# A change to a kernel

A Trainium2 kernel in Tile. Each change is traced through the code before it is run; then its result is given, and at the end why.

## The inputs

The reference program's inputs, by name, type and shape:

~~~text
x: float32 [8, 2048, 64]
adj: int32 [2048, 2048]
L0_gnn_W: float32 [64, 64]
L0_gnn_a: float32 [128, 1]
L0_gnn_node_weights: float32 [2048]
L0_gnn_node_bias: float32 [2048]
L0_gnn_ln_gamma: float32 [64]
L0_gnn_ln_beta: float32 [64]
L1_gnn_w0: float32 [1, 1]
L1_gnn_b0: float32 [1]
L1_gnn_wa: float32 [64]
L1_gnn_ba: float32 [64]
L2_gnn_W_self: float32 [64, 64]
L2_gnn_b_self: float32 [64]
L2_gnn_W_neigh: float32 [64, 64]
L2_gnn_b_neigh: float32 [64]
L2_gnn_ln_gamma: float32 [64]
L2_gnn_ln_beta: float32 [64]
L3_gnn_Wh: float32 [4, 64, 64]
L3_gnn_bh: float32 [4, 64]
L3_gnn_Wo: float32 [64, 256]
L3_gnn_bo: float32 [64]
L3_gnn_gamma: float32 [64]
L3_gnn_beta: float32 [64]
~~~

## The kernel

This version passes the check below. Parts that the changes do not touch are left out, as marked.

~~~python
from contextlib import ExitStack
import concourse.bass as bass
import concourse.tile as tile
from concourse import mybir
from concourse.masks import make_identity
from concourse._compat import with_exitstack
F32 = mybir.dt.float32
BF16 = mybir.dt.bfloat16
F16 = mybir.dt.float16
FP8 = mybir.dt.float8e4
I32 = mybir.dt.int32
U32 = mybir.dt.uint32
AF = mybir.ActivationFunctionType
ALU = mybir.AluOpType
AX = mybir.AxisListType
PSUM = bass.MemoryType.PSUM
P = 128
EPS = 1e-5
NEG = -(2.0**100)
LIFT = 60.0
LEVEL = 15.0
S_MAX = 60.0
RSQRT = float(0x5F3759DF)
@with_exitstack
def kernel_body(ctx: ExitStack, tc: tile.TileContext, ins: dict, out: bass.AP):
    nc = tc.nc
    x, adj = ins["x"], ins["adj"]
    B, N, D = x.shape
    NT = N // P
    BD = B * D
    NP = B // 2
    CW = 512
    NCH = N // CW
    TPC = CW // P
    HN = ins["L3_gnn_Wh"].shape[0]
    GN = 64
    GB = 32
    NG = P // GN
    GS = 5
    GE = GS * P
    SL = 24
    WINDOWS = [(0, 20), (10, 32), (20, 44), (32, 54), (44, 64)]
    def blocks_of(s):
        a, b = WINDOWS[s]
        return [(k, max(a, k * GB), min(b, (k + 1) * GB)) for k in range(GN // GB) if a < (k + 1) * GB and b > k * GB]
    FIRST_OF = [min(s for s in range(GS) if any(x[0] == k for x in blocks_of(s))) for k in range(GN // GB)]
    LAST_OF = [max(s for s in range(GS) if any(x[0] == k for x in blocks_of(s))) for k in range(GN // GB)]
    TOGETHER = ((0, 3), (1, 4), (2,))
    QS = [(s, x[0]) for s in range(GS) for x in blocks_of(s)]
    NQ = len(QS)
    MID = GS // 2
    FROM = [QS.index((s, WINDOWS[s][0] // GB)) * GB + WINDOWS[s][0] % GB for s in range(GS)]
    def node_block(g, k):
        return slice(g * GN + k * GB, g * GN + (k + 1) * GB)
    const = ctx.enter_context(tc.tile_pool(name="const", bufs=1))
    ident = const.tile([P, P], F32, name="ident")
# ... lines 57 to 67 left out
    def over(v, shape):
        for _ in shape[1:-1]:
            v = v.unsqueeze(1)
        return v.to_broadcast(shape)
# ... lines 72 to 80 left out
        pt = psp.tile([P, NP, P], F32, name="pt")
# ... lines 82 to 124 left out
    X = main.tile([P, NT, B, D], F32, name="X")
    deg = main.tile([P, NT], F32, name="deg")
    own_edge = main.tile([P, NT], F32, name="own_edge")
    listed = main.tile([P, NT], F32, name="listed")
    offs = main.tile([P, NT], F32, name="offs")
    ends = main.tile([P, NT], F32, name="ends")
    room = main.tile([P, 2], F32, name="room")
    SelT = main.tile([P, NT, GE], FP8, name="SelT")
    Sel = main.tile([P, NT, NG, NQ, GB], FP8, name="Sel")
    src = main.tile([P, NT, GS, NG], U32, name="src")
    bounds = main.tile([P, 3], F32, name="bounds")
    group = main.tile([P, NG], F16, name="group")
# ... lines 137 to 162 left out
        at = ap_.tile([P, N], I32, name="at", bufs=3)
# ... lines 164 to 210 left out
        held = []
# ... lines 212 to 248 left out
    before = aw.tile([P, P], F32, name="before")
    nc.gpsimd.iota(before, pattern=[[1, P]], base=0, channel_multiplier=-1, allow_small_or_imprecise_dtypes=True)
# ... lines 251 to 272 left out
    for it in range(NT):
        at = ats.pop(it) if it in ats else load(it)
        nc.scalar.dma_start(X[:, it], x[:, it * P:(it + 1) * P, :].rearrange("b p d -> p b d"))
        key = ap_.tile([P, N], F16, name="key")
        nc.vector.scalar_tensor_tensor(key, at, 0, from_end, op0=ALU.is_gt, op1=ALU.mult)
        on = ap_.tile([P, N], BF16, name="on")
        nc.scalar.activation(on, key, AF.Sign, accum_out=deg[:, it:it + 1])
        for c in range(NCH if it < DENSE else 0):
            pt = aps.tile([P, TPC, P], F32, name="pt")
# ... lines 282 to 332 left out
        nc.vector.tensor_scalar(at_, at_, float(N), None, op0=ALU.min)
# ... lines 334 to 337 left out
    wk = l0.enter_context(tc.tile_pool(name="l0k", bufs=2))
    ps_e = l0.enter_context(tc.tile_pool(name="l0pse", bufs=2, space=PSUM))
    ps_o = l0.enter_context(tc.tile_pool(name="l0pso", bufs=3, space=PSUM))
    ps_w = l0.enter_context(tc.tile_pool(name="l0psw", bufs=1, space=PSUM))
    held, zs, stats = {}, {}, {}
    def fetch(it):
        hs = wk.tile([P, GS * NG, B, D], F32, name="hs")
# ... lines 345 to 357 left out
        held[it] = hs, self_, pe
    def weights(it):
        hs, self_, pe = held[it]
# ... lines 361 to 366 left out
        held[it] = hs, self_, w, wm
    def weigh(it):
        hs, self_, w, wm = held[it]
        po = ps_o.tile([P, BD], F32, name="po")
        pd = ps_w.tile([P, B], F32, name="pd")
# ... lines 372 to 384 left out
        held[it] = po, pd
    def divide(it):
        po, pd = held.pop(it)
        rd = wk.tile([P, B], F32, name="rd")
        nc.vector.reciprocal(rd, pd)
        z = zs[it] = po.rearrange("p (b d) -> p b d", d=D)
        for b in range(B):
            nc.scalar.activation(z[:, b], z[:, b], AF.Copy, scale=rd[:, b:b + 1])
# ... lines 393 to 400 left out
        zs[it] = z, e
# ... lines 402 to 409 left out
        own = slice(it % 2 * B, it % 2 * B + B)
# ... lines 411 to 434 left out
    with ExitStack() as l1:
        wp = l1.enter_context(tc.tile_pool(name="l1w", bufs=1))
        wk = l1.enter_context(tc.tile_pool(name="l1k", bufs=2))
        pa = l1.enter_context(tc.tile_pool(name="l1pa", bufs=8, space=PSUM))
        HB = B // 2
# ... lines 440 to 452 left out
        R = wp.tile([P, NT, 3, 2, 2, HB * D], BF16, name="R")
# ... lines 454 to 472 left out
                rest = pw.tile([P, 2 * BD], F32, name="rest")
# ... lines 474 to 487 left out
                rec = wk.tile([P, HB * D], F32, name="rec")
# ... lines 489 to 497 left out
        with tc.tile_pool(name="l1r", bufs=2) as pw:
# ... lines 499 to 505 left out
        for it in range(FIRST):
            finish(it, sums[it])
        gk = l1.enter_context(tc.tile_pool(name="l1g", bufs=8))
# ... lines 509 to 537 left out
        for k, (it, jt) in enumerate(steps):
# ... lines 539 to 551 left out
    f3w = fast.enter_context(tc.tile_pool(name="f3w", bufs=1))
    recs = f3w.tile([P, NT, B], F32, name="recs")
    last_recs = f3w.tile([P, HN, B], F32, name="last_recs")
    RD = 2 * HN * NP
    recT = f3w.tile([RD, P], F32, name="recT")
    few = f3w.tile([RD, NT], F32, name="few")
# ... lines 558 to 560 left out
    def misc(shape):
        return ps_m.tile(shape, F32, name="pm")
# ... lines 563 to 566 left out
    mean_row = f3w.tile([P, P], F32, name="mean_row")
    nc.vector.memset(mean_row, 1.0 / (B * P))
    shift = f3w.tile([P, 1], F32, name="shift")
    keep = f3w.tile([P, 2], F32, name="keep")
# ... lines 571 to 575 left out
    def turn_nodes(it):
# ... lines 577 to 585 left out
    def load_weights(h):
# ... lines 587 to 590 left out
        for k in range(2):
            half = slice(k * D, (k + 1) * D)
# ... lines 593 to 595 left out
    def prepare(h):
        wb, ob = blocks[h]
        for k in range(2):
            half = slice(k * D, (k + 1) * D)
# ... lines 600 to 615 left out
    def set_shifts():
        pm = misc([P, HN])
        nc.tensor.matmul(pm, mean_row, self_sc, start=True, stop=True)
# ... lines 619 to 623 left out
    with ExitStack() as l2:
        wp = l2.enter_context(tc.tile_pool(name="l2w", bufs=1))
        wk = l2.enter_context(tc.tile_pool(name="l2k", bufs=2))
# ... lines 627 to 640 left out
        nc.vector.tensor_scalar(r_deg, deg, 1.0, None, op0=ALU.max)
# ... lines 642 to 647 left out
        with ExitStack() as turned:
            tk = turned.enter_context(tc.tile_pool(name="l2t", bufs=2))
            ps = turned.enter_context(tc.tile_pool(name="l2ps", bufs=2, space=PSUM))
            pa = turned.enter_context(tc.tile_pool(name="l2py", bufs=2, space=PSUM))
            for t in turns:
                xT = tk.tile([P, NP, P], F32, name="xT")
                transposed(xT, X[:, t], ps)
                py = pa.tile([P, NP, 2, P], F32, name="py")
# ... lines 656 to 665 left out
                rest = tk.tile([P, NP, P], F32, name="rest", bufs=3)
# ... lines 667 to 670 left out
        gk = l2.enter_context(tc.tile_pool(name="l2g", bufs=8))
        pa = l2.enter_context(tc.tile_pool(name="l2pa", bufs=4, space=PSUM))
# ... lines 673 to 685 left out
        def scaled(to, v, stats, k, b):
            rstd, nmr = stats
            own = slice(k * B + b, k * B + b + 1)
            nc.scalar.activation(to[:, b], v[:, b], AF.Identity, scale=rstd[:, own], bias=nmr[:, own])
        def both(v, stats, k, b, on_dve):
            rstd, nmr = stats
            for i, b_ in enumerate((b, b + 1, b + B // 2, b + B // 2 + 1)):
                own = slice(k * B + b_, k * B + b_ + 1)
# ... lines 694 to 751 left out
        def finish(it):
# ... lines 753 to 755 left out
            if not together:
                together.append((small.tile([P, 4, NP, 6], F32, name="l2_st")[:, 0:sizes[0]], []))
# ... lines 758 to 790 left out
        beside = {**{2 + 4 * h: (prepare, h) for h in range(HN)}, 64: (turn_nodes, 0),
# ... lines 792 to 820 left out
    ptab = dram.tile([N, 3 * BD], BF16, name="ptab")
    ktab = dram.tile([N + 1, BE], F32, name="ktab")
    no_row(ktab)
    utab = dram.tile([NT, P, BD], F32, name="utab")
    dtab = dram.tile([NT, RD, P], F32, name="dtab")
    itab = dram.tile([NT, RD, P], F32, name="itab")
    bo = rows("bo", ins["L3_gnn_bo"], f3w)
# ... lines 828 to 834 stand in the diff
        ps_m = heads.enter_context(tc.tile_pool(name="f3psm", bufs=1, space=PSUM))
        hbs = [wk.tile([P, NP, 2 * E], F32, name=f"hb{k}", bufs=1) for k in range(2)]
        for hb in hbs:
            for end in (0, 2 * E - 1):
                nc.gpsimd.memset(hb[:, :, end:end + 1], 1.0)
        Us, os, xss, xsTs, ws, pos, h2s, zs, dTs, Rs, hTs = ({} for _ in range(11))
        def quarters(W, v, hs):
            pq = ps_s.tile([P, 2, 2, 2, P], F32, name="pscore")
            for n, h in enumerate(hs):
                for k in range(2):
                    own = slice(k * D, (k + 1) * D)
                    for j in range(2):
                        to = own if j == 0 else slice((1 - k) * D, (2 - k) * D)
                        nc.tensor.matmul(pq[to, j, n].rearrange("p a n -> p (a n)"), W[own, h, own],
                                         v(h)[own, 2 * j:2 * j + 2].rearrange("p a n -> p (a n)"), start=True, stop=True)
            return pq
        def sides(it, h0):
            pu = quarters(G, lambda h: xTs[it].rearrange("p (a n) -> p a n", n=P), (h0, h0 + 1))
            if h0 == 0:
                Us[it] = wk.tile([P, NP, HN, P], F32, name="U")
            U = Us[it].rearrange("p (j a) h n -> p j a h n", j=2)
            nc.scalar.copy(U[:, :, :, h0], pu[:, :, 0])
            nc.vector.tensor_copy(U[:, :, :, h0 + 1], pu[:, :, 1])
        TURN = (0, 2, 1, 4, 3)
        steps = [(it, g, s) for it in range(NT) for g in range(NG) for s in TURN]
        OPEN, CLOSE = (0, 2), (1, 3)
        def fetch(k):
            it, g, s = steps[k]
            xss[k] = gk.tile([P, BD], F32, name="xs")
            gather(xss[k], xtab, it, s, g)
        def turn(k):
            pt = ps_t.tile([P, NP, P], F32, name="pt")
            for p in range(NP):
                nc.tensor.transpose(pt[:, p], xss[k][:, p * P:(p + 1) * P], ident)
            xsTs[k] = wk.tile([P, NP, P], F32, name="xsT", bufs=3)
            nc.scalar.copy(xsTs[k], pt)
        def score(k):
            it, g, s = steps[k]
            i0, ni = g * GN + WINDOWS[s][0], WINDOWS[s][1] - WINDOWS[s][0]
            pscore = ps_s.tile([P, 2, CW], F32, name="pscore")
            xsT = xsTs.pop(k)
            for p in range(NP):
                for k_ in range(2):
                    half = slice(k_ * D, (k_ + 1) * D)
                    f0 = p * HN * ni
                    nc.tensor.matmul(pscore[:, k_, f0:f0 + HN * ni].rearrange("p (h i) -> p h i", i=ni),
                                     xsT[half, p], Us[it][half, p, :, i0:i0 + ni], start=True, stop=True)
            w = ws[k] = wk.tile([P, 2, NP, HN, ni], F32, name="w", bufs=4)
            nc.scalar.activation(w.rearrange("p k a h i -> p k (a h i)"), pscore[:, :, 0:NP * HN * ni], AF.Exp)
            edge = Sel[:, it, g].rearrange("p q n -> p (q n)")[:, FROM[s]:FROM[s] + ni].unsqueeze(1).to_broadcast([P, NP * 2 * HN, ni])
            wt = w.rearrange("p k a h i -> p (k a h) i")
            nc.vector.scalar_tensor_tensor(wt, wt, 3.0e38, edge, op0=ALU.min, op1=ALU.mult)
        def back(k):
            it, g, s = steps[k]
            xs, w = xss.pop(k), ws.pop(k)
            for blk, a, b in blocks_of(s):
                if s == OPEN[blk]:
                    pos[it, g, blk] = ps_o.tile([P, NP, HN, GB], F32, name="po")
                po = pos[it, g, blk]
                for p in range(NP):
                    for k_ in range(2):
                        half = slice(k_ * D, (k_ + 1) * D)
                        f0 = p * P + k_ * D
                        nc.tensor.matmul(po[half, p, :, a - blk * GB:b - blk * GB], xs[:, f0:f0 + D],
                                         w[:, k_, p, :, a - WINDOWS[s][0]:b - WINDOWS[s][0]],
                                         start=(s == OPEN[blk] and p == 0), stop=(s == CLOSE[blk] and p == NP - 1))
            for blk, a, b in blocks_of(s):
                if s == CLOSE[blk]:
# ... lines 903 to 909 stand in the diff
                dTs[it] = wk.tile([2 * HN * NP, P], F32, name="dT")
                nc.sync.dma_start(dTs[it], dtab[it])
        def invert(it):
            dT = dTs.pop(it)
            rT = wk.tile([RD, P], F32, name="rT")
            nc.vector.reciprocal(rT, dT)
            nc.sync.dma_start(itab[it], rT)
            nc.vector.tensor_scalar(recT, rT, 2.0**-115, None, op0=ALU.is_ge)
            nc.vector.scalar_tensor_tensor(recT, rT, 2.0**60, recT, op0=ALU.is_le, op1=ALU.mult, accum_out=few[:, it:it + 1])
            R = Rs[it] = wk.tile([P, HN, 2, 2, P], F32, name="R", bufs=1)
            rows_of = itab[it].rearrange("(k h j a) i -> k h j (a i)", k=2, h=HN, j=2)
            for q in range(2):
                for j in range(2):
# ... lines 923 to 945 stand in the diff
                z = zs[it, h - h % 2]
                for k in range(2):
                    own = slice(k * D, (k + 1) * D)
                    for j in range(2):
# ... lines 950 to 956 stand in the diff
            hT = hTs.pop(it)
            ph = misc([P, NP, P])
            for p in range(NP):
                nc.tensor.transpose(ph[:, p], hT[:, p // 2, p % 2], ident)
            h2s[it] = wk.tile([P, B, D], F32, name="h2")
            nc.scalar.copy(h2s[it].rearrange("p b d -> p (b d)"), ph.rearrange("p a n -> p (a n)"))
            with_bo(it, nc.gpsimd)
        def with_bo(it, eng):
            hb = hbs[it % 2]
            eng.tensor_tensor(hb[:, :, 1:1 + P].rearrange("p a (k d) -> p a k d", d=D), h2s[it].rearrange("p (a k) d -> p a k d", k=2),
                              over(bo, [P, NP, 2, D]), ALU.add)
            nc.sync.dma_start(ktab[it * P:(it + 1) * P, :], hb.rearrange("p a e -> p (a e)"))
            if it == 0:
                sq = wk.tile([P, BD], F32, name="h2h", bufs=1)
                nc.scalar.activation(sq, h2s[it].rearrange("p b d -> p (b d)"), AF.Square, accum_out=shift)
        def wo_products(it, h, pool=None):
            z = zs[it, h - h % 2]
            ph = pool.tile([P, NP, P], F32, name="pscore") if pool else misc([P, NP, P])
            for p in range(NP):
# ... lines 976 to 982 stand in the diff
            elif h < HN - 1:
                nc.vector.tensor_tensor(h2s[it], h2s[it], dst, ALU.add)
            else:
                so_far = h2s[it]
                h2 = h2s[it] = wk.tile([P, B, D], F32, name="h2")
                HB = B // 2
                nc.vector.tensor_tensor(h2[:, 0:HB], so_far[:, 0:HB], dst[:, 0:HB], ALU.add)
# ... lines 990 to 1012 stand in the diff
            for k in range(2):
                half = slice(k * D, (k + 1) * D)
                nc.sync.dma_start(U2[it % 2][half, :, k], utab[it, half, :].rearrange("p (a n) -> p a n", n=P))
            selTb = pool.tile([P, GE], BF16, name="selTb")
            nc.scalar.activation(selTb, SelT[:, it], AF.Copy)
            self_ = pool.tile([P, NG, 2, GB], F32, name="self_", **kw)
            q = QS.index((MID, 0))
# ... lines 1020 to 1027 stand in the diff
        AHEAD = 7
        with tc.manual_schedule(engines=engines):
            for h in range(0, HN, 2):
                sides(0, h)
            turn_nodes(1)
            for k in range(AHEAD):
                fetch(k)
            turn(0)
            turn(1)
            score(0)
            for k in range(len(steps) + 1):
                if k + AHEAD < len(steps):
                    fetch(k + AHEAD)
                if k + 2 < len(steps):
                    turn(k + 2)
                it, j = divmod(k, PER)
                for f, t, *a in beside.get(j, ()):
                    if 0 <= it + t < (NT if t > 0 else NT - 1):
                        f(it + t, *a)
                if k + 1 < len(steps):
# ... lines 1048 to 1066 stand in the diff
        fk = fifth.enter_context(tc.tile_pool(name="f5k", bufs=2))
        ps_t = fifth.enter_context(tc.tile_pool(name="f5pst", bufs=2, space=PSUM))
        ps_s = fifth.enter_context(tc.tile_pool(name="f5pss", bufs=2, space=PSUM))
# ... lines 1070 to 1093 stand in the diff
            hs = hss[u] = gk.tile([P, NG, B, E], F32, name="hs")
            for g in range(NG):
                gather(hs[:, g].rearrange("p b e -> p (b e)"), ktab, it, s, g)
        def pairs(v):
            return v.rearrange("p g (a k) e -> p g a (k e)", k=2)[:, :, :, 1:1 + P]
# ... lines 1099 to 1105 stand in the diff
                    for g in range(NG):
                        nodes = slice(g * GN, (g + 1) * GN)
                        nc.tensor.matmul(pe[:, g].rearrange("p b d -> p (b d)"), selTb[nodes, s * P:(s + 1) * P],
                                         hi[nodes, q], start=(q == 0), stop=(q == 2))
                return
            hsT = hsTs[u] = fk.tile([P, NG, NP, P], F32, name="hsT", bufs=3)
            for g in range(NG):
# ... lines 1113 to 1125 stand in the diff
                nc.vector.tensor_tensor(pr.rearrange("p g (a k) d -> p g a (k d)", k=2),
                                        pes.pop(u).rearrange("p g (a k) d -> p g a (k d)", k=2), pairs(hs), ALU.mult)
                nc.vector.tensor_reduce(sc, pr.rearrange("p k b d -> p (k b) d"), AX.X, ALU.add)
                ws[u] = fk.tile([P, NG * B], F32, name="w_mid")
                nc.scalar.activation(ws[u], sc, AF.Exp, bias=shift)
                return
            k = blocks_of(s)[0][0]
            hsT = hsTs.pop(u)
            U = U2[it % 2]
            pscore = ps_s.tile([P, NG, B, GB], F32, name="ps2")
            for g in range(NG):
                nc.tensor.matmul(pscore[:, g].rearrange("p b i -> p (b i)"), nodes_of[it][1][:, s * P:(s + 1) * P],
                                 bar[:, g, k].rearrange("p b i -> p (b i)"), start=True, stop=False)
                for p in range(NP):
                    nc.tensor.matmul(pscore[:, g, 2 * p:2 * p + 2], hsT[:, g, p], U[:, p, :, node_block(g, k)],
                                     start=False, stop=(p == NP - 1))
# ... lines 1142 to 1162 stand in the diff
                                             wx[:, g, j * B // 2:(j + 1) * B // 2].rearrange("p b e -> p (b e)"), start=first, stop=last)
                return
            k = blocks_of(s)[0][0]
# ... lines 1166 to 1173 stand in the diff
            for k in range(2):
                nc.vector.reciprocal(rd[:, :, :, k], po[:, :, :, k * (2 * E - 1)])
            z = zs[it] = fk.tile([P, B, D], F32, name="z", bufs=6)
            z4 = z.rearrange("p (j a k) d -> p j a k d", j=2, a=2)
            po = po[:, :, :, 1:1 + P].rearrange("p j a (k d) -> p j a k d", d=D)
            nc.vector.tensor_tensor(z4[:, 0], po[:, 0], along(rd[:, 0]), ALU.mult)
            for k in range(2):
                nc.vector.tensor_tensor(z4[:, 1, :, 1 - k], po[:, 1, :, k], along(rd[:, 1, :, k]), ALU.mult)
            leaky(it)
        def leaky(it):
            nc.vector.scalar_tensor_tensor(zs[it], zs[it], 0.2, zs[it], op0=ALU.mult, op1=ALU.max)
        PAIRED = NT - 2
        def take_stats(it):
            stats[it] = norm_stats([zs[it], zs[it + 1]] if it < PAIRED else [zs[it]])
        def normalise(it):
            if it < PAIRED:
                rstd, nmr = stats[it - it % 2]
                own = slice(it % 2 * B, it % 2 * B + B)
                normed([zs[it]], (rstd[:, own], nmr[:, own]))
                return
            rstd, nmr = stats[it]
            for b in range(B):
                v, r, n = zs[it][:, b], rstd[:, b:b + 1], nmr[:, b:b + 1]
# ... lines 1197 to 1200 left out
        def with_gamma(it):
            z = zs[it]
            eng = nc.gpsimd if it < PAIRED else nc.vector
            eng.tensor_tensor(z, z, over(g3, z.shape), ALU.mult)
        def with_x(it):
            z = zs[it]
            eng = nc.vector if it % 2 or it >= PAIRED else nc.gpsimd
            eng.tensor_tensor(z, z, X[:, it], ALU.add)
# ... lines 1209 to 1214 stand in the diff
        sooner = {-3: [(divide, 0)], 2: [(divide, 1)], 3: [(take_stats, 0)], 4: [(normalise, 0)],
                  5: [(with_gamma, 0), (with_x, 0), (normalise, 1)], 6: [(with_gamma, 1)], 7: [(with_x, 1), (take_stats, 0)],
                  8: [(store, 0)], 9: [(store, 1)]}
        alone = {2: [divide], 3: [take_stats, normalise], 4: [with_gamma, with_x, take_stats], 5: [store]}
        PER = GS
        AHEAD = 5
        last = len(units) - 1
        with tc.manual_schedule(engines=engines):
            for u in range(AHEAD):
                fetch(u)
            turn(0)
            turn(1)
            score(0)
# ... lines 1228 to 1235 stand in the diff
                        if k % (2 * PER) == 0 and t0 * PER <= k < t1 * PER:
                            for f, n in fs:
                                f(k // PER + n)
                for j, fs in alone.items():
                    k = u - j - PER + 1
# ... lines 1241 to 1279 stand in the diff
        nc.vector.tensor_reduce(sb, pb, AX.X, ALU.add)
        nc.vector.tensor_copy(flag, sb)
        bad = nc.values_load(flag[0:1, 0:1], min_val=0, max_val=P * (5 + 5 * NT))
    fast.close()
    with tc.If(bad > 0), ExitStack() as anyway:
        main = anyway.enter_context(tc.tile_pool(name="gmain", bufs=1))
        small = anyway.enter_context(tc.tile_pool(name="gsmall", bufs=2))
        neg_id_bf = main.tile([P, P], BF16, name="neg_id_bf")
        nc.vector.tensor_scalar_mul(neg_id_bf, ident, NEG)
        minus_id = main.tile([P, P], F32, name="minus_id")
        nc.vector.tensor_scalar_mul(minus_id, ident, -1.0)
# ... lines 1291 to 1294 left out
        X = main.tile([P, NT, B, D], F32, name="X")
# ... lines 1296 to 1299 left out
        MT = main.tile([P, NT, N], FP8, name="MT")
# ... lines 1301 to 1305 left out
        with tc.tile_pool(name="adjp", bufs=3) as ap_, tc.tile_pool(name="adjps", bufs=4, space=PSUM) as aps:
            for it in range(NT):
                at = ap_.tile([P, N], I32, name="at")
                nc.sync.dma_start(at, adj[it * P:(it + 1) * P, :])
                off = ap_.tile([P, N], BF16, name="off")
                nc.vector.tensor_scalar(off, at, 0, None, op0=ALU.is_le)
                nc.vector.tensor_reduce(n_off[:, it:it + 1], off, AX.X, ALU.add)
                for c in range(NCH):
                    pt = aps.tile([P, TPC, P], F32, name="pt")
                    for k in range(TPC):
                        j0 = (c * TPC + k) * P
                        nc.tensor.matmul(pt[:, k], off[:, j0:j0 + P], ident_bf, start=True, stop=True)
                    dst = MT[:, c * TPC:(c + 1) * TPC, it * P:(it + 1) * P]
# ... lines 1319 to 1322 left out
                own = ap_.tile([P, P], F32, name="own")
                nc.vector.tensor_tensor(own, at[:, it * P:(it + 1) * P], ident, ALU.add)
                nc.vector.tensor_scalar(Md[:, it], own, 0.0, None, op0=ALU.is_le, saturate=False)
            deg = small.tile([P, NT], F32, name="deg")
# ... lines 1327 to 1332 left out
                pr = aps.tile([1, TPC, P], F32, name="pt")
# ... lines 1334 to 1359 left out
        with ExitStack() as l0:
# ... lines 1361 to 1363 left out
            ps = l0.enter_context(tc.tile_pool(name="l0ps", bufs=4, space=PSUM))
            pa = l0.enter_context(tc.tile_pool(name="l0pa", bufs=4, space=PSUM))
# ... lines 1366 to 1384 left out
                ph = ps.tile([P, NP, P], F32, name="pt")
# ... lines 1386 to 1398 left out
            pm8 = ps.tile([B, P], F32, name="pt")
# ... lines 1400 to 1402 left out
            pmb = ps.tile([P, B], F32, name="pt")
# ... lines 1404 to 1416 left out
            pc = ps.tile([1, NP, 2, D], F32, name="pt")
# ... lines 1418 to 1423 left out
            for b in range(B):
# ... lines 1425 to 1427 left out
                    pf = ps.tile([P, TPC, P], F32, name="pt")
# ... lines 1429 to 1433 left out
                for ih in range(2):
# ... lines 1435 to 1444 left out
                    for c in range(2):
# ... lines 1446 to 1448 left out
                        rec = wk.tile([D, CW], F32, name="rec", tag="t2")
# ... lines 1450 to 1452 left out
                if k == 1:
                    for c in range(NCH):
                        pt = ps.tile([P, TPC, P], F32, name="pt")
# ... lines 1456 to 1471 left out
        with ExitStack() as l1:
            wp = l1.enter_context(tc.tile_pool(name="l1w", bufs=1))
            wk = l1.enter_context(tc.tile_pool(name="l1k", bufs=2))
            ps = l1.enter_context(tc.tile_pool(name="l1ps", bufs=3, space=PSUM))
            pa = l1.enter_context(tc.tile_pool(name="l1pa", bufs=4, space=PSUM))
            HB = B // 2
# ... lines 1478 to 1482 left out
            R = wp.tile([P, NT, 2, 2, HB * D], F32, name="R")
            pc = [pa.tile([1, HB * D], F32, name="pa") for _ in range(2)]
            for t in range(NT):
# ... lines 1486 to 1491 left out
                for h in range(2):
                    hs = slice(h * HB * D, (h + 1) * HB * D)
# ... lines 1494 to 1501 left out
            shift = wp.tile([P, BD], F32, name="shift")
            for h in range(2):
# ... lines 1504 to 1506 left out
                for q in range(HB * D // P):
                    pm = ps.tile([P, P], F32, name="pm")
# ... lines 1509 to 1511 left out
                    pb = ps.tile([P, P], F32, name="pm")
# ... lines 1513 to 1520 left out
            for it in range(NT):
                A = wk.tile([P, NT, P], F32, name="A")
                edges(A, it)
                for h in range(2):
                    po = pa.tile([P, 2, HB * D], F32, name="pa")
# ... lines 1526 to 1531 left out
                    rec = wk.tile([P, HB * D], F32, name="rec")
# ... lines 1533 to 1537 left out
        with ExitStack() as l2:
            wp = l2.enter_context(tc.tile_pool(name="l2w", bufs=1))
            wk = l2.enter_context(tc.tile_pool(name="l2k", bufs=2))
            ps = l2.enter_context(tc.tile_pool(name="l2ps", bufs=2, space=PSUM))
            pa = l2.enter_context(tc.tile_pool(name="l2pa", bufs=4, space=PSUM))
# ... lines 1543 to 1565 left out
            for it in range(NT):
                A = wk.tile([P, NT, P], F32, name="A")
                edges(A, it)
                po = pa.tile([P, BD], F32, name="pa")
# ... lines 1570 to 1580 left out
        with ExitStack() as l3:
# ... lines 1582 to 1585 left out
            ps_s = l3.enter_context(tc.tile_pool(name="l3pss", bufs=3, space=PSUM))
            ps_o = l3.enter_context(tc.tile_pool(name="l3pso", bufs=2, space=PSUM))
            ps_m = l3.enter_context(tc.tile_pool(name="l3psm", bufs=1, space=PSUM))
            def misc(shape):
                return ps_m.tile(shape, F32, name="pm")
            M = wp.tile([P, NT, N], FP8, name="M")
# ... lines 1592 to 1597 left out
                    pd = ps_s.tile([P, TPC, P], F32, name="pscore")
# ... lines 1599 to 1694 left out
                    po = ps_o.tile([P, CW], F32, name="po")
                    for jt in range(NT):
                        pscore = ps_s.tile([P, CW], F32, name="pscore")
# ... lines 1698 to 1702 left out
                    rec = wk.tile([D, CW], F32, name="rec", bufs=1)
# ... lines 1704 to 1751 left out
    shape = inputs["x"].shape
# ... lines 1753 to 1757 left out
~~~

## The check

Each version is built for the chip and then run in the instruction-level simulator with its race detector on. The run must end, and the outputs must be finite and agree with the reference within bounds. A version can fail by a data race, a semaphore race, a deadlock, NaN or inf, wrong values, a read of memory that it has not written, or a refusal by the build. The simulator fills memory that was never written with NaN and refuses most reads of bytes that still belong to an earlier tile. Tile gives a tile its slot at its first write; tiles of one tag take their slots in the order in which the code first writes them, while other ready work may be reordered; a deadlock over slots is found when the kernel is built.

## Change 1, to the kernel above

~~~diff
--- before.py
+++ after.py
@@ -828,7 +828,7 @@
     b3 = rows("b3", ins["L3_gnn_beta"], f3w)
     with early, ExitStack() as heads:
         wk = heads.enter_context(tc.tile_pool(name="f3s", bufs=2))
-        gk = heads.enter_context(tc.tile_pool(name="f3g", bufs=12))
+        gk = heads.enter_context(tc.tile_pool(name="f3g", bufs=11))
         ps_t = heads.enter_context(tc.tile_pool(name="f3pst", bufs=1, space=PSUM))
         ps_s = heads.enter_context(tc.tile_pool(name="f3pss", bufs=2, space=PSUM))
         ps_o = heads.enter_context(tc.tile_pool(name="f3pso", bufs=2, space=PSUM))
@@ -903,7 +903,7 @@
                     if (g, blk) == (0, 0):
                         os[it] = wk.tile([P, HN, NP, P], F32, name="o", bufs=1)
                     nc.vector.tensor_copy(os[it][:, :, :, node_block(g, blk)].rearrange("p h a i -> p a h i"), pos.pop((it, g, blk)))
-            if (g, s) == (NG - 1, TURN[-1]):
+            if (g, s) == (NG - 1, TURN[-1]) and it < NT - 1:
                 rows_of = dtab[it].rearrange("(k n) i -> k (n i)", k=2)
                 for k_ in range(2):
                     nc.sync.dma_start(rows_of[k_:k_ + 1], os[it][k_ * D:k_ * D + 1].rearrange("p h a i -> p (h a i)"))
@@ -923,23 +923,27 @@
                     nc.sync.dma_start(R[q * D:(q + 1) * D, :, j].rearrange("p h a i -> p h (a i)"),
                                       rows_of[q if j == 0 else 1 - q, :, j].unsqueeze(0).to_broadcast([D, HN, 2 * P]))
         def last_invert(it):
-            dT = dTs.pop(it)
-            pd = ps_t.tile([P, RD], F32, name="pt")
-            nc.tensor.transpose(pd, dT, ident[0:RD, 0:RD])
-            pd = pd.rearrange("p (k h a) -> p h a k", k=2, h=HN)
+            pd = ps_s.tile([P, 2, CW], F32, name="pscore")
+            for h in range(HN):
+                for p in range(NP):
+                    for k in range(2):
+                        half = slice(k * D, (k + 1) * D)
+                        n = h * NP + p
+                        nc.tensor.matmul(pd[:, k, n:n + 1], os[it][half, h, p], keep[half, 1:2], start=True, stop=True)
+            pd = pd[:, :, 0:HN * NP].rearrange("p k (h a) -> p h a k", h=HN)
             rec = last_recs.rearrange("p h (a k) -> p h a k", k=2)
             nc.vector.reciprocal(rec[:, :, 0:2], pd[:, :, 0:2])
             for k in range(2):
                 nc.vector.reciprocal(rec[:, :, 2:4, k], pd[:, :, 2:4, 1 - k])
         def through_w(it, h0):
             pn = quarters(AT, lambda h: os[it][:, h], (h0, h0 + 1))
-            z = zs[it, h0] = wk.tile([P, 2, 2, 2, P], F32, name="z", bufs=4)
+            z = zs[it, h0] = wk.tile([P, 2, 2, 2, P], F32, name="z")
             flat = "p j h a n -> p (j h a n)"
             nc.scalar.copy(z.rearrange(flat), pn.rearrange(flat))
             nc.vector.scalar_tensor_tensor(z.rearrange(flat), z.rearrange(flat), 0.2, z.rearrange(flat), op0=ALU.mult, op1=ALU.max)
         def divide(it, h0):
             z = zs[it, h0].rearrange("p j h a n -> p j h (a n)")
-            nc.gpsimd.tensor_tensor(z, z, Rs[it][:, h0:h0 + 2].rearrange("p h j a n -> p j h (a n)"), ALU.mult)
+            nc.vector.tensor_tensor(z, z, Rs[it][:, h0:h0 + 2].rearrange("p h j a n -> p j h (a n)"), ALU.mult)
         def wo_all(it):
             ph = ps_s.tile([P, 2, CW], F32, name="pscore")
             for h in range(HN):
@@ -950,7 +954,7 @@
                         to = own if j == 0 else slice((1 - k) * D, (2 - k) * D)
                         nc.tensor.matmul(ph[to, j, 0:2 * P], WoT[own, h, own],
                                          z[own, j, h % 2].rearrange("p a n -> p (a n)"), start=(h == 0), stop=(h == HN - 1))
-            hTs[it] = wk.tile([P, 2, 2, P], F32, name="hT")
+            hTs[it] = wk.tile([P, 2, 2, P], F32, name="hT", bufs=1)
             nc.scalar.copy(hTs[it].rearrange("p j a n -> p j (a n)"), ph[:, :, 0:2 * P])
             nc.sync.dma_start(utab[it], hTs[it].rearrange("p j a n -> p (j a n)"))
         def turn_back(it):
@@ -976,7 +980,7 @@
                 nc.tensor.matmul(ph[:, p], z[:, p // 2, h % 2, p % 2], WoT[:, h], start=True, stop=True)
             return ph
         def add_head(it, h, ph):
-            dst = wk.tile([P, B, D], F32, name="h2h", bufs=1) if h else wk.tile([P, B, D], F32, name="h2")
+            dst = wk.tile([P, B, D], F32, name="h2h" if h else "h2a", bufs=1)
             nc.vector.tensor_tensor(dst, ph.rearrange("p a (k d) -> p (a k) d", k=2), along(last_recs[:, h]), ALU.mult)
             if h == 0:
                 h2s[it] = dst
@@ -990,23 +994,38 @@
                 for k in range(2):
                     nc.vector.tensor_tensor(h2[:, HB + 1 - k::2], so_far[:, HB + k::2], dst[:, HB + k::2], ALU.add)
                 with_bo(it, nc.vector)
+        def turn_last(it):
+                h2 = h2s[it]
                 ph = misc([P, NP, P])
                 for p in range(NP):
                     nc.tensor.transpose(ph[:, p], h2[:, 2 * p:2 * p + 2].rearrange("p b d -> p (b d)"), ident)
-                hTs[it] = wk.tile([P, 2, 2, P], F32, name="hT")
+                hTs[it] = wk.tile([P, 2, 2, P], F32, name="hT", bufs=1)
                 nc.scalar.copy(hTs[it].rearrange("p j a n -> p (j a n)"), ph.rearrange("p a n -> p (a n)"))
                 nc.sync.dma_start(utab[it], hTs[it].rearrange("p j a n -> p (j a n)"))
-        def pieces(it):
+        def pieces(it, eng=nc.gpsimd):
             h2f = h2s[it].rearrange("p b d -> p (b d)")
             hp3 = wk.tile([P, 3, BD], BF16, name="hp3")
             rest = wk.tile([P, BD], F32, name="rest", bufs=1)
             nc.scalar.copy(hp3[:, 0], h2f)
             nc.vector.tensor_tensor(rest, h2f, hp3[:, 0], ALU.subtract)
             nc.scalar.copy(hp3[:, 1], rest)
-            nc.gpsimd.tensor_tensor(hp3[:, 2], rest, hp3[:, 1], ALU.subtract)
+            eng.tensor_tensor(hp3[:, 2], rest, hp3[:, 1], ALU.subtract)
             nc.sync.dma_start(ptab[it * P:(it + 1) * P, :], hp3.rearrange("p k n -> p (k n)"))
-            nc.gpsimd.tensor_tensor(X[:, it], X[:, it], over(b3, [P, B, D]), ALU.add)
-        nodes_of, U2 = {}, []
+            eng.tensor_tensor(X[:, it], X[:, it], over(b3, [P, B, D]), ALU.add)
+        nodes_of = {}
+        U2 = [f3w.tile([P, NP, 2, P], F32, name=f"U2_{k}") for k in range(2)]
+        bar = f3w.tile([P, NG, GN // GB, B, GB], BF16, name="bar")
+        def make_bar():
+            for k in range(2):
+                nc.gpsimd.memset(U2[k], 0.0)
+            not_own = wk.tile([P, GN], F32, name="not_own", bufs=1)
+            nc.vector.tensor_tensor(not_own, ident[:, 0:GN], ident[:, GN:P], ALU.add)
+            nc.vector.tensor_scalar(not_own, not_own, -1.0, -NEG, op0=ALU.add, op1=ALU.mult)
+            nc.vector.memset(bar, 0.0)
+            for g in range(NG):
+                own = slice(g * GN, (g + 1) * GN)
+                for k in range(GN // GB):
+                    nc.vector.tensor_copy(bar[own, g, k], not_own[own, k * GB:(k + 1) * GB].unsqueeze(1).to_broadcast([GN, B, GB]))
         def node_side(it, pool, **kw):
             hi = pool.tile([P, 3, BD], BF16, name="hi")
             nc.sync.dma_start(hi.rearrange("p k n -> p (k n)"), ptab[it * P:(it + 1) * P, :])
@@ -1020,8 +1039,8 @@
             nc.scalar.activation(self_, Sel[:, it, :, q:q + 2], AF.Copy)
             return hi, selTb, self_
         beside = {
-            0: [(divide, -2, 0)], 1: [(divide, -2, 2), (sides, 1, 0)], 2: [(through_w, -1, 0)], 3: [(invert, -1), (through_w, -1, 2)],
-            4: [(wo_all, -2)], 5: [(sides, 1, 2)], 6: [(turn_back, -2)], 7: [(pieces, -2)], 8: [(turn_nodes, 2)],
+            0: [(wo_all, -2)], 1: [(sides, 1, 0)], 2: [(through_w, -1, 0)], 3: [(invert, -1)], 4: [(through_w, -1, 2)],
+            5: [(turn_back, -2)], 6: [(sides, 1, 2)], 7: [(pieces, -2), (turn_nodes, 2)], 8: [(divide, -1, 0)], 9: [(divide, -1, 2)],
         }
         PER = NG * GS
         engines = {mybir.EngineType.PE, mybir.EngineType.Activation, mybir.EngineType.DVE, mybir.EngineType.Pool}
@@ -1048,19 +1067,24 @@
                     score(k + 1)
                 if k:
                     back(k - 1)
+                if k == 3:
+                    make_bar()
+                if k == 2 * PER + 7:
+                    pm = misc([P, 1])
+                    nc.tensor.matmul(pm, mean_row, shift, start=True, stop=True)
+                    nc.vector.tensor_scalar(shift, pm, -1.0, LEVEL, op0=ALU.mult, op1=ALU.add)
             t = NT - 1
-            divide(t - 1, 2)
             through_w(t, 0)
-            wo_all(t - 1)
             through_w(t, 2)
+            last_invert(t)
             turn_back(t - 1)
-            pieces(t - 1)
             ph = wo_products(t, 0)
-            last_invert(t)
             add_head(t, 0, ph)
             for h in range(1, HN):
                 add_head(t, h, wo_products(t, h, ps_s))
-            pieces(t)
+            turn_last(t)
+            pieces(t - 1, nc.vector)
+            pieces(t, nc.vector)
     with ExitStack() as fifth:
         fp = fifth.enter_context(tc.tile_pool(name="f5w", bufs=1))
         gk = fifth.enter_context(tc.tile_pool(name="f5g", bufs=9))
@@ -1070,24 +1094,13 @@
         ps_e = fifth.enter_context(tc.tile_pool(name="f5pse", bufs=1, space=PSUM))
         ps_o = fifth.enter_context(tc.tile_pool(name="f5pso", bufs=1, space=PSUM))
         g3 = rows("g3", ins["L3_gnn_gamma"], fp)
-        pm = ps_t.tile([P, 1], F32, name="pt")
-        nc.tensor.matmul(pm, mean_row, shift, start=True, stop=True)
-        nc.vector.tensor_scalar(shift, pm, -1.0, LEVEL, op0=ALU.mult, op1=ALU.add)
-        for k in range(2):
-            U2.append(fp.tile([P, NP, 2, P], F32, name=f"U2_{k}"))
-            nc.vector.memset(U2[k], 0.0)
         for it in range(2):
             nodes_of[it] = node_side(it, fk, bufs=2)
-        not_own = fp.tile([P, GN], F32, name="not_own")
-        nc.vector.tensor_tensor(not_own, ident[:, 0:GN], ident[:, GN:P], ALU.add)
-        nc.vector.tensor_scalar(not_own, not_own, -1.0, -NEG, op0=ALU.add, op1=ALU.mult)
-        bar = fp.tile([P, NG, GN // GB, B, GB], BF16, name="bar")
-        nc.vector.memset(bar, 0.0)
-        for g in range(NG):
-            own = slice(g * GN, (g + 1) * GN)
-            for k in range(GN // GB):
-                nc.vector.tensor_copy(bar[own, g, k], not_own[own, k * GB:(k + 1) * GB].unsqueeze(1).to_broadcast([GN, B, GB]))
-        units = [(it, s) for it in range(NT) for s in range(GS)]
+        ORDER = (0, MID, 1, 3, 4)
+        BY_ROWS = (MID, 3)
+        BEGIN = [[s for s in ORDER if k in [x[0] for x in blocks_of(s)]][0] for k in range(GN // GB)]
+        END = [[s for s in ORDER if k in [x[0] for x in blocks_of(s)]][-1] for k in range(GN // GB)]
+        units = [(it, s) for it in range(NT) for s in ORDER]
         hss, hsTs, pes, ws, wxs, zs, stats, sums = ({} for _ in range(8))
         def fetch(u):
             it, s = units[u]
@@ -1099,7 +1112,7 @@
         def turn(u):
             it, s = units[u]
             hs = hss[u]
-            if s == MID:
+            if s in BY_ROWS:
                 hi, selTb, _ = nodes_of[it]
                 pe = pes[u] = ps_e.tile([P, NG, B, D], F32, name="pe")
                 for q in range(3):
@@ -1113,13 +1126,10 @@
                 pt = ps_t.tile([P, NP, P], F32, name="pt")
                 for p in range(NP):
                     nc.tensor.transpose(pt[:, p], pairs(hs)[:, g, p], ident)
-                if g and s % 4:
-                    nc.vector.tensor_copy(hsT[:, g], pt)
-                else:
-                    nc.scalar.copy(hsT[:, g], pt)
+                nc.scalar.copy(hsT[:, g], pt)
         def score(u):
             it, s = units[u]
-            if s == MID:
+            if s in BY_ROWS:
                 hs = hss[u]
                 pr = fk.tile([P, NG, B, D], F32, name="pr", bufs=1)
                 sc = fk.tile([P, NG * B], F32, name="sc")
@@ -1142,21 +1152,29 @@
             ws[u] = fk.tile([P, NG, B, GB], F32, name="w2", bufs=3)
             nc.scalar.activation(ws[u].rearrange("p g b i -> p (g b i)"), pscore.rearrange("p g b i -> p (g b i)"), AF.Exp, bias=shift)
         def weigh(u):
-            if units[u][1] != MID:
+            it, s = units[u]
+            if s not in BY_ROWS:
+                return
+            if s != MID:
+                w = fk.tile([P, NG, B, GB], F32, name="w2", bufs=3)
+                own = Sel[:, it, :, QS.index((s, blocks_of(s)[0][0]))]
+                nc.vector.tensor_tensor(w, own.unsqueeze(2).to_broadcast(w.shape),
+                                        ws[u].rearrange("p (g b) -> p g b", g=NG).unsqueeze(3).to_broadcast(w.shape), ALU.mult)
+                ws[u] = w
                 return
             wx = wxs[u] = fk.tile([P, NG, B, E], F32, name="wx", bufs=1)
             nc.vector.tensor_tensor(wx.rearrange("p g b e -> p (g b) e"), hss[u].rearrange("p g b e -> p (g b) e"),
                                     ws[u].unsqueeze(2).to_broadcast([P, NG * B, E]), ALU.mult)
         def back(u):
             it, s = units[u]
-            if s == 0:
+            if s == ORDER[0]:
                 sums[it] = ps_o.tile([P, 2, CW], F32, name="po")
             po = sums[it][:, :, 0:B // 2 * E].rearrange("p j (b e) -> p j b e", e=E)
             hs, w = hss.pop(u), ws.pop(u)
             if s == MID:
                 self_, wx = nodes_of[it][2], wxs.pop(u)
                 for k in range(GN // GB):
-                    first, last = s == FIRST_OF[k], s == LAST_OF[k]
+                    first, last = s == BEGIN[k], s == END[k]
                     for j in range(2):
                         for g in range(NG):
                             nc.tensor.matmul(po[node_block(g, k), j].rearrange("p b e -> p (b e)"), self_[:, g, k],
@@ -1166,8 +1184,8 @@
             for t in range(B):
                 j, b = divmod(t, B // 2)
                 for g in range(NG):
-                    nc.tensor.matmul(po[node_block(g, k), j, b], w[:, g, t], hs[:, g, t], start=(s == FIRST_OF[k] and b == 0),
-                                     stop=(s == LAST_OF[k] and b == B // 2 - 1))
+                    nc.tensor.matmul(po[node_block(g, k), j, b], w[:, g, t], hs[:, g, t], start=(s == BEGIN[k] and b == 0),
+                                     stop=(s == END[k] and b == B // 2 - 1))
         def divide(it):
             po = sums.pop(it)[:, :, 0:B // 2 * E].rearrange("p j (a e) -> p j a e", e=2 * E)
             rd = recs[:, it].rearrange("p (j a k) -> p j a k", j=2, a=2)
@@ -1209,6 +1227,33 @@
         def store(it):
             normalise(it)
             nc.sync.dma_start(out[:, it * P:(it + 1) * P, :].rearrange("b p d -> p b d"), zs[it])
+        nbad = fp.tile([P, 10], F32, name="nbad")
+        chk = fp.tile([P, NT * B], BF16, name="chk")
+        def many_recs(c, rec):
+            recf = rec.rearrange("p t b -> p (t b)")
+            n = recf.shape[1]
+            nc.vector.tensor_scalar(chk[:, 0:n], recf, 2.0**-115, None, op0=ALU.is_ge)
+            nc.vector.scalar_tensor_tensor(chk[:, 0:n], recf, 2.0**60, chk[:, 0:n], op0=ALU.is_le, op1=ALU.mult, accum_out=nbad[:, c:c + 1])
+            nc.vector.tensor_scalar(nbad[:, c:c + 1], nbad[:, c:c + 1], float(n), None, op0=ALU.not_equal)
+        def look():
+            many_recs(8, last_recs)
+            nc.vector.memset(nbad[:, 9:10], 0.0)
+            nc.vector.tensor_reduce(nbad[0:RD, 9:10], few[:, 0:NT - 1], AX.X, ALU.add)
+            nc.vector.tensor_scalar(nbad[0:RD, 9:10], nbad[0:RD, 9:10], float((NT - 1) * P), None, op0=ALU.not_equal)
+            lack = fp.tile([P, 5, NT], F32, name="lack")
+            nc.vector.tensor_tensor(lack[:, 0], listed, deg, ALU.not_equal)
+            nc.vector.tensor_scalar(lack[:, 1], ends, room[:, 1:2], None, op0=ALU.is_gt)
+            nc.vector.tensor_scalar(lack[:, 3], offs, room[:, 0:1], None, op0=ALU.is_lt)
+            crowd = fp.tile([P, NG, GN], F32, name="crowd")
+            nc.vector.tensor_copy(crowd, group.unsqueeze(2).to_broadcast(crowd.shape))
+            pc = ps_t.tile([P, NT], F32, name="pt")
+            nc.tensor.matmul(pc, crowd.rearrange("p g n -> p (g n)"), deg, start=True, stop=True)
+            nc.vector.tensor_scalar(lack[:, 4], pc, float(GE), None, op0=ALU.is_gt)
+            nc.vector.tensor_scalar(lack[:, 2], own_edge, 0.0, None, op0=ALU.is_le)
+            nc.vector.tensor_reduce(nbad[:, 1:6], lack, AX.X, ALU.add)
+            nc.vector.tensor_tensor(bounds[:, 0:1], bounds[:, 0:1], bounds[:, 1:2], ALU.add)
+            nc.vector.tensor_copy(bounds[:, 1:2], bounds[:, 2:3])
+            nc.vector.tensor_scalar(nbad[:, 6:8], bounds[:, 0:2], S_MAX, 1.0, op0=ALU.is_le, op1=ALU.not_equal)
         after = {-3: [(divide, 0)], 2: [(divide, 1)], 3: [(take_stats, 0)],
                  5: [(normalise, 0)], 6: [(with_gamma, 0), (with_x, 0)], 8: [(normalise, 1)], 9: [(with_gamma, 1)],
                  10: [(with_x, 1), (take_stats, 0)], 11: [(store, 0)], 13: [(store, 1)]}
@@ -1228,8 +1273,6 @@
             for u in range(len(units) + 6):
                 if u + AHEAD <= last:
                     fetch(u + AHEAD)
-                if u + 2 <= last:
-                    turn(u + 2)
                 for plan, t0, t1 in ((after, 0, PAIRED - 2), (sooner, PAIRED - 2, PAIRED)):
                     for j, fs in plan.items():
                         k = u - j - 2 * PER + 1
@@ -1241,39 +1284,19 @@
                     if k % PER == 0 and PAIRED * PER <= k < len(units):
                         for f in fs:
                             f(k // PER)
+                if u + 2 <= last:
+                    turn(u + 2)
                 if u <= last:
                     weigh(u)
                 if u + 1 <= last:
                     score(u + 1)
                 if 1 <= u <= last + 1:
                     back(u - 1)
+                if u == 2 * PER:
+                    look()
                 if u % PER == 1 and 1 < u // PER + 1 < NT:
                     nodes_of[u // PER + 1] = node_side(u // PER + 1, fk, bufs=2)
-        nbad = fp.tile([P, 10], F32, name="nbad")
-        chk = fp.tile([P, NT * B], BF16, name="chk")
-        for c, rec in ((0, recs), (8, last_recs)):
-            recf = rec.rearrange("p t b -> p (t b)")
-            n = recf.shape[1]
-            nc.vector.tensor_scalar(chk[:, 0:n], recf, 2.0**-115, None, op0=ALU.is_ge)
-            nc.vector.scalar_tensor_tensor(chk[:, 0:n], recf, 2.0**60, chk[:, 0:n], op0=ALU.is_le, op1=ALU.mult, accum_out=nbad[:, c:c + 1])
-            nc.vector.tensor_scalar(nbad[:, c:c + 1], nbad[:, c:c + 1], float(n), None, op0=ALU.not_equal)
-        nc.vector.memset(nbad[:, 9:10], 0.0)
-        nc.vector.tensor_reduce(nbad[0:RD, 9:10], few[:, 0:NT - 1], AX.X, ALU.add)
-        nc.vector.tensor_scalar(nbad[0:RD, 9:10], nbad[0:RD, 9:10], float((NT - 1) * P), None, op0=ALU.not_equal)
-        lack = fp.tile([P, 5, NT], F32, name="lack")
-        nc.vector.tensor_tensor(lack[:, 0], listed, deg, ALU.not_equal)
-        nc.vector.tensor_scalar(lack[:, 1], ends, room[:, 1:2], None, op0=ALU.is_gt)
-        nc.vector.tensor_scalar(lack[:, 3], offs, room[:, 0:1], None, op0=ALU.is_lt)
-        crowd = fp.tile([P, NG, GN], F32, name="crowd")
-        nc.vector.tensor_copy(crowd, group.unsqueeze(2).to_broadcast(crowd.shape))
-        pc = ps_t.tile([P, NT], F32, name="pt")
-        nc.tensor.matmul(pc, crowd.rearrange("p g n -> p (g n)"), deg, start=True, stop=True)
-        nc.vector.tensor_scalar(lack[:, 4], pc, float(GE), None, op0=ALU.is_gt)
-        nc.vector.tensor_scalar(lack[:, 2], own_edge, 0.0, None, op0=ALU.is_le)
-        nc.vector.tensor_reduce(nbad[:, 1:6], lack, AX.X, ALU.add)
-        nc.vector.tensor_tensor(bounds[:, 0:1], bounds[:, 0:1], bounds[:, 1:2], ALU.add)
-        nc.vector.tensor_copy(bounds[:, 1:2], bounds[:, 2:3])
-        nc.vector.tensor_scalar(nbad[:, 6:8], bounds[:, 0:2], S_MAX, 1.0, op0=ALU.is_le, op1=ALU.not_equal)
+        many_recs(0, recs)
         pb = ps_t.tile([1, 10], F32, name="pt")
         nc.tensor.matmul(pb, ones_col, nbad, start=True, stop=True)
         sb = fp.tile([1, 1], F32, name="sb")
~~~

### Trace

1. Hunks in order.
   - `gk` in heads goes from 12 to 11 buffers (tag `xs`).
   - The `dtab` round trip is skipped for the last tile.
   - `last_invert` uses matmuls with `keep[half, 1:2]` into `pscore`.
   - Tag `z` drops 4 to 2, and `hT` 2 to 1. Head `divide` moves from Pool to DVE.
   - `add_head` uses the new tag `h2a`. `turn_last` is split off, and `pieces` takes an engine.
   - `U2` and `bar` move to `f3w`, with `make_bar` at k == 3. The shift finalisation moves to k == 27.
   - `beside` and the tail are reordered.
   - Layer five gets `ORDER = (0, 2, 1, 3, 4)`, `BY_ROWS = (2, 3)`, and `BEGIN`/`END`. Its `weigh` has a new branch writing `w2`.
   - All `hsT` copies run on ScalarE. `turn(u + 2)` moves after the plans. The checks move into `look()` at u == 10.

2. Sizes. The code gives D = 64 and P = 2D. B = 8, HN = 4 and E = 65 fit the shapes. In heads PSUM, `pt` takes 1 bank, `pscore` 2 × 2, `po` 2 × 1 and `pm` 1, which makes 8. Nothing is added, because `pd` now sits in a `pscore` slot and the new `misc([P, 1])` uses `pm`. In layer five `pt` is 2, `ps2` 2, `pe` 2 and `po` 2, again 8.

3. SBUF in heads. Added per partition: `U2` 8192, `bar` 2048, `not_own` 256, `h2a` 2048. Removed: `z` 8192, `hT` 2048, `xs` 2048. The net is +256 bytes. The full total cannot be formed from the printed lines. Growth is small.

4. `beside` for tile T, with PER = 10. During it = T+1: `through_w(T,0)` at j=2, `invert(T)` at 3, `through_w(T,2)` at 4, `divide` at 8 and 9. During it = T+2: `wo_all` at 0, `turn_back` at 5, `pieces` at 7. The loop runs to k = len(steps), where it = NT and j = 0. There `wo_all(NT-2)` satisfies `0 <= it + t < NT - 1`, so it is issued. The tail omits `wo_all` and both divides, and `divide(NT-2, ·)` ran at j = 8, 9 of it = NT-1. Nothing is lost or doubled.

5. Tag `z` with 2 slots: z(T,0) is written at j=2 and takes the slot of z(T-1,0), whose last reader `wo_all(T-1)` was at j=0 of the same trip. z(T,2) at j=4 is alike. In the tail, `wo_all(t-1)` precedes both `through_w(t, ·)`. This fits.

6. Tag `o` has `bufs=1`. Does `through_w(T,2)` at j=4 read it too late? `TURN` is (0,2,1,4,3) and `CLOSE[0]` = 1, so block 0 closes at index 2. `back(k - 1)` therefore writes the new `os[it]` at k ≡ 3, one trip before `through_w(it-1, 2)` reads the old one. The new tile's first write, the DVE `tensor_copy`, must wait for PE matmuls that stand later in the code.

7. Can that wait close a cycle?
   - PE after `back(2)` has the transposes of `turn(6)`. They need `pt` freed by the ScalarE copy of turn(5), and `xss[6]`, gathered long before.
   - Then `quarters` needs a `pscore` slot. The order is pq(tw0), score(3), score(4), pq(tw2), so it takes score(3)'s slot, freed by the ScalarE `Exp`.
   - On ScalarE, exp(4) needs the `w` slot of step 0, one of 4, freed by `back(0)`. The `xsT` copy needs the slot freed by score(3).
   - On DVE, score(4)'s masking is issued before the blocked copy.
   - No instruction ahead of the `through_w` matmuls depends on DVE work at or behind that copy. DVE stalls, PE reads `os[it-1]`, the slot is freed and DVE goes on. The old tile keeps its bytes until that read, so neither a race nor a stale read follows.

8. `po` tiles during the stall: `ps_o` has 2 slots, block 0's being freed by that same DVE copy. The next opening is `back(5)` at k ≡ 6, behind `through_w` on PE. There is no cycle here either.

9. `last_invert`: `os[it][half, h, p]` is [64, 128] and `keep[half, 1:2]` is [64, 1], so each output is [128, 1] at `pd[:, k, n]`. Row halves 0 and 1 write different banks (CW = 512 fp32). The Trainium skill's PSUM page makes that the safe case for different row tiles. Repeated `start=True` clears bits, not data. Layout (k, h·NP+p) equals the former dT row order. The result is the denominator only if `keep[:, 1]` is one at partitions 0 and 64 and zero elsewhere. The lines that fill `keep` are left out, so this stays open.

10. Tail tags: `turn_back(t-1)` takes `h2`; head 0 takes `h2a`; heads 1 to 3 take `h2h`; head 3 also takes the second `h2`. `pieces` then reads both `h2` tiles. `hT` with one slot: t-1's is read by its DMA and `turn_back`, both issued before `turn_last` writes. `last_invert` precedes `add_head(t, 0)`.

11. Shift: the accumulated sum comes from `turn_back(0)` at it=2, j=5, k=25. The matmul and rewrite come at k=27. The accumulation is guarded by `it == 0`, so no later write adds to it. `make_bar` writes `U2` and `bar` once, before any layer-five use. Its constants are unchanged: own gives 0, other gives -2^100.

12. Layer-five accumulation. Windows 0 and 1 lie in block 0, window 2 in both, 3 and 4 in block 1. `BEGIN` = [0, 2] and `END` = [1, 4]. Unit 0 starts block 0; MID accumulates there and starts block 1 on its own quadrants; 1 closes block 0; 3 accumulates; 4 closes. The start clears only bank × quadrant, and g, k select quadrants 0 to 3 separately. This is consistent.

13. Window 3 by rows: `pe` is the three-piece h_i chosen by `selTb`, dotted with `hs`. `QS.index((3, 1))` = 4 names the block-1 mask. `own.unsqueeze(2)` is [P, NG, 1, GB] and the weights [P, NG, B, 1], both broadcasting to [P, NG, B, GB]. Both inputs are SBUF, legal on VectorE. `back` goes through the ordinary branch with this `w`. Unselected slots get a finite weight times zero, as far as the hidden `no_row` keeps the gathered row finite.

14. Slots in layer five: `pe` (1) is written in turn(1) before the loop and read in score(1) at u=0; turn(3) comes at u=1. `w2` (3): `weigh(u)`, `score(u+1)` and `back(u-1)` hold u-1, u, u+1. `po` (1): the plans divide tile 0 at u=6, before `back(5)` opens tile 1; for the odd tile, u=11 before `back(10)`. `node_side(2)` at u=6 reuses what turn(3), score(4) and `back(1)` last read.

15. `look()` at u=10: `few`, `last_recs` and `deg` are complete by the printed lines. It fills `nbad` columns 1 to 9, and `many_recs(0, recs)` fills column 0 after the last divide. `pc` takes a `pt` slot in order on PE and is freed by the DVE compare.

16. Weighing: no printed line gives a failure. The riskiest new access is `through_w(T,2)` reading `os[T]` after the next `o` tile is asked for. It is closed by the fact that `quarters` needs only ScalarE to free its slot. The open points are the contents of `keep[:, 1]` and the SBUF total with `U2` in `f3w`. The forecast is a pass.

Verdict before the run: it passes the check (chance of passing: 77 in 100).

### Result

The version passed the check. It also gave the right result on a Trainium2 chip.

## Why change 1 passed

A near version deadlocked:

~~~text
DeadlockException: Deadlock detected!
Tile h2_15080 (needed by I-15081, InstTensorTensor from kernel.py::993) is waiting for a slot of tag 'h2' (without tag= or offset=, a tile's tag is its name) of pool 'f3s' (bufs=2); all of that tag's slots are held by h2_15046, h2_15055.
If the tiles on a line above must be live at the same time, raise bufs= for their tag or give some of them another tag.
  line 1777, in kernel: with tile.TileContext(nc) as tc:
~~~

From that version to this one:

~~~diff
--- before.py
+++ after.py
@@ -955,5 +955,5 @@
                         nc.tensor.matmul(ph[to, j, 0:2 * P], WoT[own, h, own],
                                          z[own, j, h % 2].rearrange("p a n -> p (a n)"), start=(h == 0), stop=(h == HN - 1))
-            hTs[it] = wk.tile([P, 2, 2, P], F32, name="hT")
+            hTs[it] = wk.tile([P, 2, 2, P], F32, name="hT", bufs=1)
             nc.scalar.copy(hTs[it].rearrange("p j a n -> p j (a n)"), ph[:, :, 0:2 * P])
             nc.sync.dma_start(utab[it], hTs[it].rearrange("p j a n -> p (j a n)"))
@@ -981,5 +981,5 @@
             return ph
         def add_head(it, h, ph):
-            dst = wk.tile([P, B, D], F32, name="h2h", bufs=1) if h else wk.tile([P, B, D], F32, name="h2")
+            dst = wk.tile([P, B, D], F32, name="h2h" if h else "h2a", bufs=1)
             nc.vector.tensor_tensor(dst, ph.rearrange("p a (k d) -> p (a k) d", k=2), along(last_recs[:, h]), ALU.mult)
             if h == 0:
@@ -1000,5 +1000,5 @@
                 for p in range(NP):
                     nc.tensor.transpose(ph[:, p], h2[:, 2 * p:2 * p + 2].rearrange("p b d -> p (b d)"), ident)
-                hTs[it] = wk.tile([P, 2, 2, P], F32, name="hT")
+                hTs[it] = wk.tile([P, 2, 2, P], F32, name="hT", bufs=1)
                 nc.scalar.copy(hTs[it].rearrange("p j a n -> p (j a n)"), ph.rearrange("p a n -> p (a n)"))
                 nc.sync.dma_start(utab[it], hTs[it].rearrange("p j a n -> p (j a n)"))
@@ -1070,5 +1070,5 @@
                 if k == 3:
                     make_bar()
-                if k == 2 * PER + 4:
+                if k == 2 * PER + 7:
                     pm = misc([P, 1])
                     nc.tensor.matmul(pm, mean_row, shift, start=True, stop=True)
~~~

The place most easily broken is the tail's count of `h2` tiles. The change moves `pieces(t - 1, nc.vector)` behind `add_head` and `turn_last`. So the `h2` from `turn_back(t - 1)` stays live while all heads of the last tile are added. The last `add_head` writes a new `h2` while it still reads `so_far`, the head 0 tile. With all three under one tag, two slots would have to hold three live tiles. `name="h2h" if h else "h2a"` gives head 0 its own tag, leaving two for `h2`.

The near version named head 0's tile `h2`. Its message says that `h2_15080` waits for a slot while `h2_15046` and `h2_15055` hold both. Likely these are the tiles of `turn_back(t - 1)` and head 0. The first is freed only by `pieces`, later in the code, and the second only by the additions that fill `h2_15080`. The rule comes from the message. In the old kernel `pieces(t - 1)` stood before `add_head(t, 0, ph)`, which protected it.

The near version also read `shift` at k = 24, before `turn_back(0)` accumulates it at k = 25. By the printed lines that is too early (not run). `2 * PER + 7` gives 27.

The trace in hindsight. The forecast was right. Step 10 decides it: "head 0 takes `h2a`" and head 3 takes "the second `h2`". It lists the tags but never says that three live tiles would share two slots. Step 16 instead ranks `through_w(T,2)` against the single `o` slot as riskiest, a real hazard that step 7 closes. Step 11 correctly puts the sum at k=25 and its use at k=27.

Recounted: +256 bytes, 8 banks in each part, `QS` index 4, divides at u=6 and u=11.

Steps 9, 13 and 3 rested on left-out lines: the contents of `keep`, `no_row`, and the SBUF total. The pass settles them for the check, and the chip result was right too.

To carry over. When a tile's last reader is moved later in a kernel's tail, count the tiles of its tag that are live at each new first write, including one that the same instruction still reads, against `bufs`.
